# A change to a kernel

A Trainium2 kernel in Tile for eight cores. Each change is traced through the code before it is run; then its result is given, and at the end why.

## The inputs

From the reference program:

~~~python
kernel_name = 'mk_adj_preln_d1_adj_512_c73bf2'
_drawn_inputs = setup_float32
def setup_float32(seed: int = 0):
    np.random.seed(seed)
    _w = jnp.asarray
    def _rec_inputs():
        import jax
        import jax.numpy as jnp
        _gk = jax.random.key(0)
        x = -0.0002928 + 1 * jax.random.normal(jax.random.fold_in(_gk, 1), (16, 1024, 512), jnp.float32)
        _w = (1.0 + jnp.arange(1024, dtype=jnp.float32)) ** -0.5
        _w = _w / _w.mean()
        _pij = jnp.clip(0.0078125 * _w[:, None] * _w[None, :], 0.0, 1.0)
        _a = jax.random.uniform(jax.random.fold_in(_gk, 2), (1024, 1024)) < _pij
        _a = jnp.logical_or(_a, jnp.eye(1024, dtype=bool))
        _af = _a.astype(jnp.float32)
        adj = _af
        return x, adj
    x, adj = _rec_inputs()
    def _L0_gnn_setup():
        import jax, jax.numpy as jnp
        import numpy as np
        B, N, D = (4, 2048, 512)
        H, HD = (8, 64)
        key = jax.random.key(0)
        ks = jax.random.split(key, 6)
        x = jax.random.normal(ks[0], (B, N, D), dtype=jnp.float32)
        adj = (jax.random.uniform(ks[1], (N, N)) < 0.1).astype(jnp.float32)
        adj = jnp.maximum(adj, jnp.eye(N, dtype=jnp.float32))
        s = 0.02
        Wq = jax.random.normal(ks[2], (D, H * HD), dtype=jnp.float32) * s
        Wk = jax.random.normal(ks[3], (D, H * HD), dtype=jnp.float32) * s
        Wv = jax.random.normal(ks[4], (D, H * HD), dtype=jnp.float32) * s
        bq = jnp.zeros((H * HD,), dtype=jnp.float32)
        bk = jnp.zeros((H * HD,), dtype=jnp.float32)
        bv = jnp.zeros((H * HD,), dtype=jnp.float32)
        return {'x': x, 'adj': adj, 'Wq': Wq, 'bq': bq, 'Wk': Wk, 'bk': bk, 'Wv': Wv, 'bv': bv}
    _L0_gnn_all = _L0_gnn_setup()
    _L0_gnn_in = {k: v for k, v in _L0_gnn_all.items() if k in ('Wq', 'bq', 'Wk', 'bk', 'Wv', 'bv', )}
    del _L0_gnn_all
    return {
        "x": x,
        "adj": adj,
        "L0_gnn_Wq": _L0_gnn_in["Wq"],
        "L0_gnn_bq": _L0_gnn_in["bq"],
        "L0_gnn_Wk": _L0_gnn_in["Wk"],
        "L0_gnn_bk": _L0_gnn_in["bk"],
        "L0_gnn_Wv": _L0_gnn_in["Wv"],
        "L0_gnn_bv": _L0_gnn_in["bv"],
    }
def setup_float32(seed=0):
    import zlib
    import numpy as np
    out = dict(_drawn_inputs(seed))
    spreads = {'L0_gnn_bq': (0.0, 0.8), 'L0_gnn_bk': (0.0, 0.8), 'L0_gnn_bv': (0.0, 0.1)}
    factors = {'L0_gnn_Wq': 7.476, 'L0_gnn_Wk': 6.99}
    for name, (base, spread) in spreads.items():
        noise = np.random.default_rng([zlib.crc32(name.encode()), seed]).standard_normal(out[name].shape)
        drawn = base * np.exp(spread * noise) if base else spread * noise
        out[name] = jnp.asarray(drawn.astype(out[name].dtype))
    for name, factor in factors.items():
        out[name] = (out[name] * factor).astype(out[name].dtype)
    return out
def setup_inputs():
    return {k: jnp.asarray(v).astype(jnp.bfloat16) for k, v in setup_float32(0).items()}
~~~

## The kernel

This version passes the check below.

~~~python
import concourse.bass as bass
import concourse.tile as tile
from concourse import mybir
from concourse.masks import make_identity
from concourse.libnrt import PhysicalAddress, get_dma_mask_from_physical, logical_to_physical_core_id
ACT = mybir.ActivationFunctionType
ALU = mybir.AluOpType
BF = mybir.dt.bfloat16
F32 = mybir.dt.float32
ET = mybir.EngineType
def input_shard_spec():
    return {}
def kernel(tc, ins, outs):
    nc = tc.nc
    units = [(0, hp, qh * 512, 512) for hp in range(4) for qh in range(2)]
    units += [(1, hp, qh * 512, 512) for hh in ((0, 1), (2, 3)) for qh in range(2) for hp in hh][:6]
    units += [(1, hp, q0, 256) for q0 in (512, 768) for hp in (2, 3)]
    steps = [(u, i) for u, unit in enumerate(units) for i in range(unit[3] // 128)]
    first_step = [steps.index((u, 0)) for u in range(len(units))]
    pieces = [
        (0, range(0, 8), 0, 256),
        (0, range(0, 8), 256, 256),
        (1, range(0, 4), 0, 256),
        (1, range(4, 8), 0, 256),
        (1, range(0, 4), 256, 256),
        (1, range(4, 6), 256, 256),
        (1, range(6, 8), 256, 256),
    ]
    place = []
    for b, hp, q0, qn in units:
        for c, (pb, ts, c0, cn) in enumerate(pieces):
            if pb == b and q0 // 128 in ts and c0 <= hp * 128 < c0 + cn:
                r0 = q0 // 128 - ts[0]
                place.append((c, slice(r0, r0 + qn // 128), slice(hp * 128 - c0, hp * 128 - c0 + 128)))
    opens = {[p[0] for p in place].index(c) for c in range(len(pieces))}
    closes = {len(place) - 1 - [p[0] for p in place][::-1].index(c) for c in range(len(pieces))}
    with tc.sbuf_pool(name="flags", bufs=1) as fp:
        flags = fp.tile([128, 8], F32, name="flags")
        need = fp.tile([1, 1], mybir.dt.int32, name="need")
        fast_path(tc, ins, outs, units, steps, first_step, pieces, place, opens, closes, flags, need)
        bad = nc.values_load(need[0:1, 0:1], min_val=0, max_val=1)
        with tc.If(bad != 0):
            exact_path(tc, ins, outs)
def fast_path(tc, ins, outs, units, steps, first_step, pieces, place, opens, closes, flags, need):
    nc = tc.nc
    x, adj = ins["x"], ins["adj"]
    wq, wk, wv = ins["L0_gnn_Wq"], ins["L0_gnn_Wk"], ins["L0_gnn_Wv"]
    bq, bk, bv = ins["L0_gnn_bq"], ins["L0_gnn_bk"], ins["L0_gnn_bv"]
    out = outs[0]
    G, npieces = len(steps), len(pieces)
    with (
        tc.sbuf_pool(name="const", bufs=1) as cp,
        tc.sbuf_pool(name="work", bufs=1) as wp,
        tc.psum_pool(name="ps", bufs=1) as pp,
    ):
        lands = [
            nc.dram_tensor(f"land{c}", [8, 128, len(ts) * cn], BF, kind="Internal")[:]
            for c, (_, ts, _, cn) in enumerate(pieces)
        ]
        xs = cp.tile([128, 16, 512], BF, name="xs")
        wq_s = cp.tile([128, 4, 512], BF, name="wq_s")
        wk_s = cp.tile([128, 4, 512], BF, name="wk_s")
        wv_s = cp.tile([128, 4, 512], BF, name="wv_s")
        bqk = cp.tile([128, 2, 4], BF, name="bqk")
        bv_s = cp.tile([128, 512], BF, name="bv_s")
        ident = cp.tile([128, 128], BF, name="ident")
        neghalf = cp.tile([128, 4], F32, name="neghalf")
        bqk32 = cp.tile([128, 2, 4], F32, name="bqk32")
        hT = [cp.tile([128, 8, 4, 128], BF, name=f"hT{b}") for b in range(2)]
        hn1 = cp.tile([128, 8, 512], BF, name="hn1")
        QT = [cp.tile([128, 4, 1024], BF, name=f"QT{b}") for b in range(2)]
        KT = [cp.tile([128, 4, 1024], BF, name=f"KT{b}") for b in range(2)]
        V = [cp.tile([128, 8, 8, 65], BF, name=f"V{b}") for b in range(2)]
        maskT = cp.tile([128, 8, 1024], BF, name="maskT")
        sum_all = cp.tile([128, 128], F32, name="sum_all")
        mv = cp.tile([128, 16, 2], F32, name="mv")
        rstd = cp.tile([128, 16], F32, name="rstd")
        pid = nc.sync.partition_id()
        xv = x.rearrange("b (t p) d -> p (b t) d", p=128)[:, bass.ds(pid * 16, 16), :]
        wqv = wq.rearrange("(k p) n -> p k n", p=128)
        nc.scalar.dma_start(out=wq_s[:, 0:2, :], in_=wqv[:, 0:2, :])
        for t in range(4):
            nc.sync.dma_start(out=xs[:, t, :], in_=xv[:, t, :])
        nc.scalar.dma_start(out=wq_s[:, 2:4, :], in_=wqv[:, 2:4, :])
        nc.sync.dma_start(out=wk_s[:], in_=wk.rearrange("(k p) n -> p k n", p=128))
        nc.sync.dma_start(out=xs[:, 4:6, :], in_=xv[:, 4:6, :])
        nc.sync.dma_start(out=xs[:, 6:8, :], in_=xv[:, 6:8, :])
        nc.sync.dma_start(out=wv_s[:], in_=wv.rearrange("(k p) n -> p k n", p=128))
        nc.sync.dma_start_transpose(out=maskT[:, :, 0:512], in_=adj[0:512, :])
        nc.sync.dma_start_transpose(out=maskT[:, :, 512:1024], in_=adj[512:1024, :])
        for t in range(8, 16, 4):
            nc.sync.dma_start(out=xs[:, t : t + 4, :], in_=xv[:, t : t + 4, :])
        warm = cp.tile([128, 512], BF, name="warm")
        nc.vector.memset(warm[:], 0.0)
        nc.vector.memset(flags[:], 1.0)
        with tc.manual_schedule(engines={ET.Pool}):
            make_identity(nc, ident[:])
            nc.gpsimd.memset(neghalf[:], -0.5)
            with nc.allow_non_contiguous_dma("bias"):
                nc.gpsimd.dma_start(out=bqk[:, 0, :], in_=bq.rearrange("(h p) -> p h", p=128))
                nc.gpsimd.dma_start(out=bqk[:, 1, :], in_=bk.rearrange("(h p) -> p h", p=128))
        def ln_stats(ts):
            sts = []
            for n, t in enumerate(ts):
                st = wp.tile([128, 6], F32, name="st", bufs=4)
                sts.append(st)
                nc.vector.bn_stats(out=st[:], in_=xs[:, t, :])
                if n:
                    nc.vector.bn_aggr(out=mv[:, t - 1, :], in_=sts[n - 1][:])
            nc.vector.bn_aggr(out=mv[:, ts[-1], :], in_=sts[-1][:])
        def ln_rstd(ts):
            r, n = rstd[:, ts[0] : ts[-1] + 1], len(ts)
            nc.gpsimd.tensor_scalar(
                out=r, in0=mv[:, ts[0] : ts[-1] + 1, 1], scalar1=1e-5, scalar2=1.0, op0=ALU.add, op1=ALU.mult
            )
            nc.gpsimd.tensor_tensor(out=r, in0=r, in1=neghalf[:, :n], op=ALU.pow)
        def psum(tag, shape, dt):
            return pp.tile(shape, dt, name="f_" + tag, tag="S" if tag == "S" else "FP", bufs=3 if tag == "S" else 2)
        def ln_norm(t, hn):
            nc.vector.tensor_scalar(
                out=hn, in0=xs[:, t, :], scalar1=mv[:, t, 0:1], scalar2=rstd[:, t : t + 1],
                op0=ALU.subtract, op1=ALU.mult,
            )
        def ln_tile(tag, t, eng=1):
            hn = wp.tile([128, 512], BF, name="hn", bufs=4)
            ln_norm(t, hn[:])
            ln_turn(tag, t, hn, eng)
        def ln_turn(tag, t, hn, eng):
            ps = psum(tag, [128, 4, 128], BF)
            for d in range(4):
                nc.tensor.transpose(ps[:, d, :], hn[:, d * 128 : (d + 1) * 128], ident[:])
            relu(hT[0][:, t, :, :], ps[:], eng)
        def relu(dst, src, eng):
            if eng:
                nc.scalar.activation(dst, src, ACT.Relu)
            else:
                nc.vector.tensor_scalar(out=dst, in0=src, scalar1=0.0, scalar2=None, op0=ALU.max)
        def qk_tile(ps, which, t):
            w = wq_s if which == 0 else wk_s
            for d in range(4):
                nc.tensor.matmul(
                    ps[:, t * 128 : (t + 1) * 128], lhsT=w[:, d, 0:128], rhs=hT[0][:, t, d, :],
                    start=(t == 0 and d == 0), stop=(t == 3 and d == 3), skip_group_check=True,
                )
        def mask_ne(half, k0, n):
            m = maskT[:, k0 : k0 + n, half * 512 : (half + 1) * 512]
            nc.vector.tensor_scalar(out=m, in0=m, scalar1=0.0, scalar2=None, op0=ALU.not_equal)
        def bias_residual(t):
            nc.gpsimd.tensor_tensor(out=xs[:, t, :], in0=xs[:, t, :], in1=bv_s[:], op=ALU.add)
        def f_qk(tag, b, which, hp, half, eng=0):
            w = wq_s if which == 0 else wk_s
            ps = psum(tag, [128, 512], F32)
            for d in range(4):
                nc.tensor.matmul(
                    ps[:], lhsT=w[:, d, hp * 128 : (hp + 1) * 128], rhs=hT[b][:, 4 * half : 4 * half + 4, d, :],
                    start=(d == 0), stop=(d == 3),
                )
                if d == 1:
                    yield
            qk_out(ps, b, which, hp, half, eng)
        def qk_out(ps, b, which, hp, half, eng):
            dsl = (QT[b] if which == 0 else KT[b])[:, hp, half * 512 : (half + 1) * 512]
            if eng:
                nc.scalar.activation(dsl, ps[:], ACT.Identity, bias=bqk32[:, which, hp : hp + 1])
            else:
                nc.vector.tensor_scalar(
                    out=dsl, in0=ps[:], scalar1=bqk32[:, which, hp : hp + 1], scalar2=None, op0=ALU.add
                )
        def v_mms(ps, b, kt, ds=range(4)):
            for d in ds:
                nc.tensor.matmul(ps, lhsT=hT[b][:, kt, d, :], rhs=wv_s[:, d, :], start=(d == 0), stop=(d == 3))
        def v_out(ps, b, kt, eng):
            src = ps.rearrange("p (h d) -> p h d", h=8)
            if eng:
                nc.scalar.activation(V[b][:, kt, :, 0:64], src, ACT.Copy)
            else:
                nc.vector.tensor_copy(V[b][:, kt, :, 0:64], src)
        def f_v(tag, b, kt, eng=0):
            ps = psum(tag, [128, 512], F32)
            v_mms(ps[:], b, kt, (0, 1))
            yield
            v_mms(ps[:], b, kt, (2, 3))
            v_out(ps[:], b, kt, eng)
        P, pvt = {}, {}
        def s_step(g):
            u, i = steps[g]
            b, hp, q0, qn = units[u]
            P[(u, i)] = wp.tile([128, 2, 2, 512], BF, name="P", bufs=13)
            tiles = []
            n = 512 // qn
            for r in range(2):
                ps = psum("S", [128, 2, 512], F32)
                for k in range(n):
                    kt = (2 * i + r) * n + k
                    for j in range(2):
                        nc.tensor.matmul(
                            ps[:, j, k * qn : (k + 1) * qn],
                            lhsT=KT[b][64 * j : 64 * j + 64, hp, kt * 128 : (kt + 1) * 128],
                            rhs=QT[b][64 * j : 64 * j + 64, hp, q0 : q0 + qn],
                            start=(k == 0), stop=(k == n - 1), skip_group_check=True,
                        )
                tiles.append(ps)
            return tiles
        def exp_step(g, tiles, r):
            nc.scalar.activation(P[steps[g]][:, r, :, :], tiles[r][:], ACT.Exp, scale=0.125)
        def s_exp(g):
            tiles = s_step(g)
            for r in range(2):
                exp_step(g, tiles, r)
        def mask_step(g):
            u, i = steps[g]
            b, hp, q0, qn = units[u]
            Pt = P[(u, i)]
            if qn == 512:
                m = maskT[:, 2 * i : 2 * i + 2, q0 : q0 + qn].unsqueeze(2).broadcast_to([128, 2, 2, 512])
                nc.vector.tensor_tensor(out=Pt[:], in0=Pt[:], in1=m, op=ALU.mult)
                return
            for r in range(2):
                k0 = (2 * i + r) * 2
                m = maskT[:, k0 : k0 + 2, q0 : q0 + qn].unsqueeze(1).broadcast_to([128, 2, 2, qn])
                p = Pt[:, r].rearrange("p j (k q) -> p j k q", k=2)
                nc.vector.tensor_tensor(out=p, in0=p, in1=m, op=ALU.mult)
        def pv_step(n, tag):
            u, i = steps[n]
            b, hp, q0, qn = units[u]
            if qn == 512:
                j, half = divmod(i, 2)
                work = [(kt, j) for kt in range(4 * half, 4 * half + 4)]
                begin, end = half == 0, half == 1
            else:
                work = [(kt, j) for kt in range(4 * i, 4 * i + 4) for j in range(2)]
                begin, end = i == 0, i == 1
            if begin:
                pvt[u] = psum(tag, [128, 4, 65], F32)
            pv, w, nq = pvt[u], 512 // qn, qn // 128
            for m, (kt, j) in enumerate(work):
                Pt, r, k = P[(u, kt // (2 * w))], kt // w % 2, kt % w
                for qt in range(nq):
                    nc.tensor.matmul(
                        pv[:, qt if w == 1 else j * nq + qt, :],
                        lhsT=Pt[:, r, j, k * qn + qt * 128 : k * qn + (qt + 1) * 128],
                        rhs=V[b][:, kt, 2 * hp + j, :],
                        start=(begin and m == 0 and qt == 0), stop=(end and m == len(work) - 1 and qt == nq - 1),
                        skip_group_check=True,
                    )
            if end:
                epilogue(u, j if qn == 512 else None)
        tmps, stages, nrec = {}, {}, [0]
        def epilogue(u, j):
            b, hp, q0, qn = units[u]
            pv, nq = pvt[u], qn // 128
            if not j:
                tmps[u] = wp.tile([128, nq, 128], BF, name=f"tmp{nq}", bufs=2)
            tmp = tmps[u]
            sums = sum_all[:, nrec[0] : nrec[0] + 4]
            nrec[0] += 4
            nc.vector.tensor_scalar(out=sums, in0=pv[:, :, 64], scalar1=2.0**-110, scalar2=None, op0=ALU.max)
            rec = wp.tile([128, 4], F32, name="rec", bufs=2)
            nc.vector.reciprocal(out=rec[:], in_=sums)
            dst = tmp[:].rearrange("p t (j d) -> p j t d", j=2) if j is None else tmp[:, :, 64 * j : 64 * j + 64]
            src, rb = pv[:, :, 0:64], rec[:].unsqueeze(2).broadcast_to([128, 4, 64])
            if j is None:
                src, rb = (a.rearrange("p (j t) d -> p j t d", j=2) for a in (src, rb))
            nc.vector.tensor_tensor(out=dst, in0=src, in1=rb, op=ALU.mult)
            if j != 0:
                c, rows, cols = place[u]
                if u in opens:
                    _, ts, _, cn = pieces[c]
                    stages[c] = wp.tile([128, len(ts), cn], BF, name=f"stg{len(ts)}", bufs=2)
                eng = nc.vector if u >= 13 else nc.gpsimd
                t0 = b * 8 + q0 // 128
                eng.tensor_tensor(
                    out=stages[c][:, rows, cols], in0=tmp[:],
                    in1=xs[:, t0 : t0 + nq, hp * 128 : (hp + 1) * 128], op=ALU.add,
                )
                if u in closes:
                    send(c)
        outv = out.rearrange("(r b) (t p) d -> p r b t d", b=2, p=128)
        def engines8(ps, pd):
            mask = get_dma_mask_from_physical(ps, pd)
            picked = [e for e in range(16) if mask >> e & 1][-8:]
            return sum(1 << e for e in picked)
        def send(c):
            b, ts, c0, cn = pieces[c]
            n = len(ts)
            cols = slice(c0, c0 + cn)
            last = c == npieces - 1
            for arm in tc.SwitchCoreId([ET.Pool, ET.SP] + ([ET.Activation] if last else [])):
                rank = arm.logical % 8
                if rank == 0:
                    if c == 0:
                        cc.wait_entry_barrier(synchronizes=lands + [flags[:]])
                    nc.sync.dma_start(out=outv[:, 0, b, ts[0] : ts[-1] + 1, cols], in_=stages[c][:])
                    cc.wait_inc(cc.sems[c], 56, acquire=[lands[c]])
                    landv = lands[c].rearrange("r p (t d) -> p r t d", t=n)
                    for t in range(n):
                        (nc.scalar if last and t % 2 else nc.sync).dma_start(
                            out=outv[:, 1:8, b, ts[t], cols], in_=landv[:, 1:8, t, :]
                        )
                else:
                    dst = logical_to_physical_core_id(arm.logical - rank, arm.node_id_4, trn_type="TRN2")
                    pa = PhysicalAddress.from_phys(dst, node_id=arm.node_id_4)
                    cc.remote_dma(
                        lands[c][rank], stages[c][:].rearrange("p t d -> p (t d)"), remote_sem=cc.sems[c],
                        pid=pa.pnc, routing_id=pa.rid, dma_engine_mask=engines8(arm.pa.phys, dst),
                    )
        proj, seen = [], set()
        for u, (b, hp, q0, qn) in enumerate(units):
            g0, qh = first_step[u], q0 // 512
            for key, due in (((b, 0, hp, qh), g0 - 1), ((b, 1, hp, 0), g0 - 1), ((b, 1, hp, 1), g0 + 1)):
                if key not in seen and u:
                    proj.append((due, f_qk) + key)
                seen.add(key)
        proj.insert(0, (1, f_qk, 0, 1, 0, 1))
        for b in range(2):
            for kt in range(0 if b else 2, 8):
                proj.append((32 * b + 7.5 + (0.7 if kt > 3 else 0), f_v, b, kt))
        proj.sort(key=lambda p: p[0])
        proj = proj[1:]
        plan = {g: [[], []] for g in range(G + 3)}
        nf = 0
        for g in range(2, G):
            want = 3 * (g - 1) if g <= 8 else 21 + 1.52 * (g - 8) if g <= 40 else 69.64 + 1.0 * (g - 40)
            while nf < min(int(want), 2 * len(proj)):
                plan[g][0].append(nf)
                nf += 1
        for n in range(G):
            plan[n + 8 - sum(n >= m for m in (33, 39, 45, 51, 57, 59))][1].append(n)
        active = [None]
        on_act = set()
        for g in range(2, G):
            f = plan[g][0]
            for n in f:
                if n % 2 and (g < 9 and (n // 2) % 2 or 9 <= g < 20 or g >= 20 and n == f[0] and len(f) > 1):
                    on_act.add(n // 2)
        def do_fill(g, n):
            _, fn, *args = proj[n // 2]
            if n % 2 == 0:
                tag = "PV" if g < 8 and n // 2 % 2 else "F"
                active[0] = fn(tag, *args, int(n // 2 in on_act))
                next(active[0])
            else:
                for _ in active[0]:
                    pass
        def do_pv(n):
            pv_step(n, "F" if n >= G - 8 and steps[n][0] % 2 else "PV")
        def safe(dst, c0, c1):
            r = sum_all[:, c0:c1]
            lo = wp.tile([128, c1 - c0], F32, name=f"lo{c0}")
            nc.vector.tensor_scalar(out=lo[:], in0=r, scalar1=2.0**-100, scalar2=None, op0=ALU.is_ge)
            nc.vector.scalar_tensor_tensor(out=lo[:], in0=r, scalar=2.0**100, in1=lo[:], op0=ALU.is_le, op1=ALU.mult)
            nc.vector.tensor_reduce(out=dst, in_=lo[:], axis=mybir.AxisListType.X, op=ALU.min)
        def whole(gen):
            for _ in gen:
                pass
        def bn(t):
            st = wp.tile([128, 6], F32, name="st", bufs=4)
            nc.vector.bn_stats(out=st[:], in_=xs[:, t, :])
            return st
        def aggr(t, st):
            nc.vector.bn_aggr(out=mv[:, t, :], in_=st[:])
        with tc.manual_schedule(engines={ET.PE, ET.Activation, ET.DVE, ET.Pool}):
            wps = psum("F", [128, 512], F32)
            for n in range(21):
                nc.tensor.matmul(wps[:], lhsT=warm[:, 0:128], rhs=warm[:], start=True, stop=True)
            ln_stats([0, 1])
            ln_stats([2, 3])
            ln_rstd([0, 1])
            nc.gpsimd.tensor_copy(bqk32[:], bqk[:])
            ln_rstd([2, 3])
            nc.gpsimd.dma_start(out=bv_s[:], in_=bv.rearrange("(o n) -> o n", o=1).broadcast_to([128, 512]))
            hns = [wp.tile([128, 512], BF, name="hn", bufs=8) for t in range(8)]
            for t in range(4):
                ln_norm(t, hns[t][:])
            qps = psum("F", [128, 512], F32)
            kps = psum("PV", [128, 512], F32)
            for t in range(3):
                ln_turn("S", t, hns[t], int(t < 2))
            qk_tile(qps, 0, 0)
            qk_tile(kps, 1, 0)
            ln_turn("S", 3, hns[3], 0)
            for t in range(1, 4):
                qk_tile(qps, 0, t)
                qk_tile(kps, 1, t)
            qk_out(qps, 0, 0, 0, 0, 1)
            qk_out(kps, 0, 1, 0, 0, 1)
            ln_stats([4, 5])
            ln_rstd([4, 5])
            ln_stats([6, 7])
            ln_rstd([6, 7])
            for b in range(2):
                nc.gpsimd.memset(V[b][:, :, :, 64:65], 1.0)
            s_exp(0)
            s_exp(1)
            def turn2(tag, t):
                ps = psum(tag, [128, 2, 4, 128], BF)
                for r in range(2):
                    for d in range(4):
                        nc.tensor.transpose(ps[:, r, d, :], hns[t + r][:, d * 128 : (d + 1) * 128], ident[:])
                return ps
            for t in range(4, 8):
                ln_norm(t, hns[t][:])
            ps45 = turn2("F", 4)
            ps67 = turn2("PV", 6)
            relu(hT[0][:, 4:6, :, :], ps45[:], 0)
            relu(hT[0][:, 6:8, :, :], ps67[:], 0)
            vps = psum("S", [128, 2, 512], F32)
            v_mms(vps[:, 0, :], 0, 0)
            v_out(vps[:, 0, :], 0, 0, 1)
            whole(f_qk("F", 0, 1, 0, 1, 0))
            v_mms(vps[:, 1, :], 0, 1)
            v_out(vps[:, 1, :], 0, 1, 1)
            mask_ne(0, 0, 8)
            mask_step(0)
            cc = None
            for g in range(2, G + 1):
                fills, pvs = plan[g]
                if g < G:
                    tiles = s_step(g)
                    exp_step(g, tiles, 0)
                first = fills[:1] if fills and (fills[0] % 2 or len(fills) > 1) else []
                if not (first and first[0] % 2 == 0):
                    mask_step(g - 1)
                for n in first:
                    do_fill(g, n)
                if g < G:
                    exp_step(g, tiles, 1)
                if first and first[0] % 2 == 0:
                    mask_step(g - 1)
                for n in pvs:
                    do_pv(n)
                for n in fills[len(first) :]:
                    do_fill(g, n)
                if g == 2:
                    for t in range(8):
                        bias_residual(t)
                if g == 4:
                    mask_ne(1, 0, 8)
                if 6 <= g < 14:
                    ln_stats([g + 2])
                    if g % 2:
                        ln_rstd([g + 1, g + 2])
                if g in (9, 11, 13, 15):
                    ln_norm(g - 1, hn1[:, g - 9, :])
                    ln_norm(g, hn1[:, g - 8, :])
                if g in (12, 16):
                    t0 = g - 12
                    h2 = hn1[:, t0 : t0 + 4, :].rearrange("p t d -> p (t d)")
                    nc.vector.tensor_scalar(out=h2, in0=h2, scalar1=0.0, scalar2=None, op0=ALU.max)
                    nc.sync.dma_start_transpose(
                        out=hT[1][:, t0 : t0 + 4, :, :].rearrange("p t d q -> p (t d) q"), in_=h2
                    )
                if 16 <= g < 24:
                    bias_residual(g - 8)
                if g == 18:
                    ctx = tc.collective(replica_groups=[list(range(8))], shared_outs=lands + [flags[:]], sems=npieces + 1)
                    cc = ctx.__enter__()
            flags_mine = cp.tile([128, 2], F32, name="flags_mine")
            for g in range(G + 1, G + 3):
                for n in plan[g][1]:
                    do_pv(n)
                if g == G + 1:
                    safe(flags_mine[:, 0:1], 0, 120)
            safe(flags_mine[:, 1:2], 120, 128)
            mine = cp.tile([128, 1], F32, name="mine")
            nc.vector.tensor_tensor(out=mine[:], in0=flags_mine[:, 0:1], in1=flags_mine[:, 1:2], op=ALU.mult)
            for arm in tc.SwitchCoreId([ET.Pool]):
                rank = arm.logical % 8
                if rank == 0:
                    cc.wait_inc(cc.sems[npieces], 56, acquire=[flags[:]])
                    nc.gpsimd.tensor_copy(flags[:, 0:1], mine[:])
                else:
                    dst = logical_to_physical_core_id(arm.logical - rank, arm.node_id_4, trn_type="TRN2")
                    pa = PhysicalAddress.from_phys(dst, node_id=arm.node_id_4)
                    cc.remote_dma(
                        flags[:, rank : rank + 1], mine[:], remote_sem=cc.sems[npieces],
                        pid=pa.pnc, routing_id=pa.rid, dma_engine_mask=engines8(arm.pa.phys, dst),
                    )
            worst = cp.tile([128, 1], F32, name="worst")
            nc.vector.tensor_reduce(out=worst[:], in_=flags[:], axis=mybir.AxisListType.X, op=ALU.min)
            ones = cp.tile([128, 1], F32, name="ones")
            nc.vector.memset(ones[:], 1.0)
            nps = psum("F", [1, 1], F32)
            nc.tensor.matmul(nps[:], lhsT=worst[:], rhs=ones[:], start=True, stop=True)
            nc.vector.tensor_scalar(out=need[:], in0=nps[:], scalar1=127.5, scalar2=None, op0=ALU.is_lt)
        ctx.__exit__(None, None, None)
def exact_path(tc, ins, outs):
    nc = tc.nc
    x, adj, out = ins["x"], ins["adj"], outs[0]
    with (
        tc.sbuf_pool(name="ex", bufs=1) as cp,
        tc.sbuf_pool(name="ew", bufs=2) as wp,
        tc.psum_pool(name="ep", bufs=1) as pp,
    ):
        ident = cp.tile([128, 128], F32, name="eident")
        make_identity(nc, ident[:])
        identb = cp.tile([128, 128], BF, name="eidentb")
        nc.vector.tensor_copy(identb[:], ident[:])
        neghalf = cp.tile([128, 8], F32, name="eneghalf")
        nc.vector.memset(neghalf[:], -0.5)
        w, bias = [], []
        for k in "qkv":
            wb = cp.tile([128, 4, 512], BF, name=f"ewb{k}")
            nc.sync.dma_start(out=wb[:], in_=ins[f"L0_gnn_W{k}"].rearrange("(k p) n -> p k n", p=128))
            wf = cp.tile([128, 4, 512], F32, name=f"ew{k}")
            nc.vector.tensor_copy(wf[:], wb[:])
            w.append(wf)
            bb = cp.tile([128, 512], BF, name=f"eb{k}")
            nc.sync.dma_start(
                out=bb[:], in_=ins[f"L0_gnn_b{k}"].rearrange("(o n) -> o n", o=1).broadcast_to([128, 512])
            )
            bias.append(bb)
        adj_s = cp.tile([128, 8, 1024], BF, name="eadj")
        nc.sync.dma_start(out=adj_s[:], in_=adj.rearrange("(t p) k -> p t k", p=128))
        hidden = cp.tile([128, 8, 1024], F32, name="ehidden")
        nc.vector.tensor_scalar(
            out=hidden[:], in0=adj_s[:], scalar1=0.0, scalar2=-1.0e9, op0=ALU.is_equal, op1=ALU.mult
        )
        with tc.For_i(0, 16, 1) as b:
            xb = cp.tile([128, 8, 512], BF, name="exb")
            xd = x[bass.ds(b, 1), :, :].rearrange("o (t p) d -> p (o t) d", p=128)
            od = out[bass.ds(b, 1), :, :].rearrange("o (t p) d -> p (o t) d", p=128)
            nc.sync.dma_start(out=xb[:], in_=xd)
            hT = cp.tile([128, 4, 1024], F32, name="ehT")
            QKT = [cp.tile([128, 4, 1024], F32, name=f"eT{i}") for i in range(2)]
            V = cp.tile([128, 8, 512], BF, name="eV")
            res = cp.tile([128, 8, 512], BF, name="eres")
            def flip(src, dst):
                ps = pp.tile([128, 4, 128], F32, name="etp")
                for d in range(4):
                    nc.tensor.transpose(ps[:, d, :], src[:, d * 128 : (d + 1) * 128], ident[:])
                nc.vector.tensor_copy(dst, ps[:])
            for t in range(8):
                st = wp.tile([128, 6], F32, name="est")
                mv = wp.tile([128, 2], F32, name="emv")
                nc.vector.bn_stats(out=st[:], in_=xb[:, t, :])
                nc.vector.bn_aggr(out=mv[:], in_=st[:])
                r = wp.tile([128, 1], F32, name="er")
                nc.gpsimd.tensor_scalar(out=r[:], in0=mv[:, 1:2], scalar1=1e-5, scalar2=1.0, op0=ALU.add, op1=ALU.mult)
                nc.gpsimd.tensor_tensor(out=r[:], in0=r[:], in1=neghalf[:, 0:1], op=ALU.pow)
                h = wp.tile([128, 512], F32, name="eh")
                nc.vector.tensor_scalar(
                    out=h[:], in0=xb[:, t, :], scalar1=mv[:, 0:1], scalar2=r[:], op0=ALU.subtract, op1=ALU.mult
                )
                nc.vector.tensor_scalar(out=h[:], in0=h[:], scalar1=0.0, scalar2=None, op0=ALU.max)
                flip(h, hT[:, :, t * 128 : (t + 1) * 128])
            for t in range(8):
                for i in range(3):
                    ps = pp.tile([128, 512], F32, name="eps")
                    for d in range(4):
                        nc.tensor.matmul(
                            ps[:], lhsT=hT[:, d, t * 128 : (t + 1) * 128], rhs=w[i][:, d, :],
                            start=(d == 0), stop=(d == 3),
                        )
                    if i == 2:
                        nc.vector.tensor_tensor(out=V[:, t, :], in0=ps[:], in1=bias[i][:], op=ALU.add)
                    else:
                        y = wp.tile([128, 512], F32, name="ey")
                        nc.vector.tensor_tensor(out=y[:], in0=ps[:], in1=bias[i][:], op=ALU.add)
                        flip(y, QKT[i][:, :, t * 128 : (t + 1) * 128])
            for h in range(8):
                hp, rows = h // 2, slice(64 * (h % 2), 64 * (h % 2) + 64)
                for t in range(8):
                    ps = pp.tile([128, 2, 512], F32, name="esc")
                    for half in range(2):
                        nc.tensor.matmul(
                            ps[:, half, :], lhsT=QKT[0][rows, hp, t * 128 : (t + 1) * 128],
                            rhs=QKT[1][rows, hp, half * 512 : (half + 1) * 512], start=True, stop=True,
                        )
                    sc = wp.tile([128, 1024], F32, name="es")
                    nc.vector.scalar_tensor_tensor(
                        out=sc[:], in0=ps[:].rearrange("p a b -> p (a b)"), scalar=0.125, in1=hidden[:, t, :],
                        op0=ALU.mult, op1=ALU.add,
                    )
                    m = wp.tile([128, 1], F32, name="em")
                    nc.vector.tensor_reduce(out=m[:], in_=sc[:], axis=mybir.AxisListType.X, op=ALU.max)
                    nc.vector.tensor_scalar(out=m[:], in0=m[:], scalar1=-1.0, scalar2=None, op0=ALU.mult)
                    p = wp.tile([128, 1024], BF, name="ep")
                    total = wp.tile([128, 1], F32, name="etot")
                    nc.scalar.activation(p[:], sc[:], ACT.Exp, bias=m[:], accum_out=total[:])
                    pT = wp.tile([128, 8, 128], BF, name="epT")
                    pps = pp.tile([128, 8, 128], BF, name="epp")
                    for k in range(8):
                        nc.tensor.transpose(pps[:, k, :], p[:, k * 128 : (k + 1) * 128], identb[:])
                    nc.vector.tensor_copy(pT[:], pps[:])
                    ops = pp.tile([128, 64], F32, name="eo")
                    for k in range(8):
                        nc.tensor.matmul(
                            ops[:], lhsT=pT[:, k, :], rhs=V[:, k, h * 64 : (h + 1) * 64], start=(k == 0), stop=(k == 7)
                        )
                    nc.vector.reciprocal(out=total[:], in_=total[:])
                    nc.vector.scalar_tensor_tensor(
                        out=res[:, t, h * 64 : (h + 1) * 64], in0=ops[:], scalar=total[:, 0:1],
                        in1=xb[:, t, h * 64 : (h + 1) * 64], op0=ALU.mult, op1=ALU.add,
                    )
            nc.sync.dma_start(out=od, in_=res[:])
~~~

## The check

Each version is built for the chip and then run in the instruction-level simulator with its race detector on. The run must end, and the outputs must be finite and agree with the reference within bounds. A version can fail by a data race, a semaphore race, a deadlock, NaN or inf, wrong values, a read of memory that it has not written, or a refusal by the build. The simulator fills memory that was never written with NaN and refuses most reads of bytes that still belong to an earlier tile. Tile gives a tile its slot at its first write; tiles of one tag take their slots in the order in which the code first writes them, while other ready work may be reordered; a deadlock over slots is found when the kernel is built.

## Change 1, to the kernel above

~~~diff
--- before.py
+++ after.py
@@ -13,8 +13,8 @@
 def kernel(tc, ins, outs):
     nc = tc.nc
     units = [(0, hp, qh * 512, 512) for hp in range(4) for qh in range(2)]
-    units += [(1, hp, qh * 512, 512) for hh in ((0, 1), (2, 3)) for qh in range(2) for hp in hh][:6]
-    units += [(1, hp, q0, 256) for q0 in (512, 768) for hp in (2, 3)]
+    units += [(1, hp, qh * 512, 512) for qh in range(2) for hp in (0, 1)]
+    units += [(1, hp, q0, 256) for q0 in range(0, 1024, 256) for hp in (2, 3)]
     steps = [(u, i) for u, unit in enumerate(units) for i in range(unit[3] // 128)]
     first_step = [steps.index((u, 0)) for u in range(len(units))]
     pieces = [
@@ -22,18 +22,24 @@
         (0, range(0, 8), 256, 256),
         (1, range(0, 4), 0, 256),
         (1, range(4, 8), 0, 256),
-        (1, range(0, 4), 256, 256),
+        (1, range(0, 2), 256, 256),
+        (1, range(2, 4), 256, 256),
         (1, range(4, 6), 256, 256),
-        (1, range(6, 8), 256, 256),
+        (1, range(6, 7), 256, 256),
+        (1, range(7, 8), 256, 256),
     ]
     place = []
     for b, hp, q0, qn in units:
+        own = range(q0 // 128, (q0 + qn) // 128)
+        hits = []
         for c, (pb, ts, c0, cn) in enumerate(pieces):
-            if pb == b and q0 // 128 in ts and c0 <= hp * 128 < c0 + cn:
-                r0 = q0 // 128 - ts[0]
-                place.append((c, slice(r0, r0 + qn // 128), slice(hp * 128 - c0, hp * 128 - c0 + 128)))
-    opens = {[p[0] for p in place].index(c) for c in range(len(pieces))}
-    closes = {len(place) - 1 - [p[0] for p in place][::-1].index(c) for c in range(len(pieces))}
+            both = [t for t in own if t in ts]
+            if pb == b and both and c0 <= hp * 128 < c0 + cn:
+                hits.append((c, both[0] - own[0], len(both), both[0] - ts[0], hp * 128 - c0))
+        place.append(hits)
+    order = [(c, u) for u, hits in enumerate(place) for c, *_ in hits]
+    opens = {c: min(u for d, u in order if d == c) for c in range(len(pieces))}
+    closes = {c: max(u for d, u in order if d == c) for c in range(len(pieces))}
     with tc.sbuf_pool(name="flags", bufs=1) as fp:
         flags = fp.tile([128, 8], F32, name="flags")
         need = fp.tile([1, 1], mybir.dt.int32, name="need")
@@ -207,6 +213,14 @@
             tiles = s_step(g)
             for r in range(2):
                 exp_step(g, tiles, r)
+        def mask_half(g, r, rows=slice(0, 256), heads=range(2), eng=None):
+            u, i = steps[g]
+            b, hp, q0, qn = units[u]
+            k0, n = (2 * i + r) * 2, rows.stop - rows.start
+            h0, nh = heads[0], len(heads)
+            m = maskT[:, k0 : k0 + 2, q0 + rows.start : q0 + rows.stop].unsqueeze(1).broadcast_to([128, nh, 2, n])
+            p = P[(u, i)][:, r, h0 : h0 + nh].rearrange("p j (k q) -> p j k q", k=2)[:, :, :, rows]
+            (eng or nc.vector).tensor_tensor(out=p, in0=p, in1=m, op=ALU.mult)
         def mask_step(g):
             u, i = steps[g]
             b, hp, q0, qn = units[u]
@@ -215,11 +229,17 @@
                 m = maskT[:, 2 * i : 2 * i + 2, q0 : q0 + qn].unsqueeze(2).broadcast_to([128, 2, 2, 512])
                 nc.vector.tensor_tensor(out=Pt[:], in0=Pt[:], in1=m, op=ALU.mult)
                 return
-            for r in range(2):
-                k0 = (2 * i + r) * 2
-                m = maskT[:, k0 : k0 + 2, q0 : q0 + qn].unsqueeze(1).broadcast_to([128, 2, 2, qn])
-                p = Pt[:, r].rearrange("p j (k q) -> p j k q", k=2)
-                nc.vector.tensor_tensor(out=p, in0=p, in1=m, op=ALU.mult)
+            if g == G - 1:
+                mask_half(g, 0)
+                for k in range(2):
+                    mask_half(g, 1, slice(128 * k, 128 * k + 128))
+            elif g >= G - 6:
+                mask_half(g, 0)
+                mask_half(g, 1, heads=[0])
+                mask_half(g, 1, heads=[1], eng=nc.gpsimd)
+            else:
+                mask_half(g, 0)
+                mask_half(g, 1)
         def pv_step(n, tag):
             u, i = steps[n]
             b, hp, q0, qn = units[u]
@@ -230,6 +250,20 @@
             else:
                 work = [(kt, j) for kt in range(4 * i, 4 * i + 4) for j in range(2)]
                 begin, end = i == 0, i == 1
+            if u == len(units) - 1:
+                if begin:
+                    pvt[u] = [psum("S", [128, 2, 65], F32) for _ in range(2)]
+                for qt in range(2):
+                    for m, (kt, j) in enumerate(work):
+                        nc.tensor.matmul(
+                            pvt[u][qt][:, j, :],
+                            lhsT=P[(u, kt // 4)][:, kt // 2 % 2, j, kt % 2 * 256 + qt * 128 : kt % 2 * 256 + (qt + 1) * 128],
+                            rhs=V[b][:, kt, 2 * hp + j, :], start=(begin and m == 0), stop=(end and m == len(work) - 1),
+                            skip_group_check=True,
+                        )
+                    if end:
+                        last_half(pvt[u][qt], qt)
+                return
             if begin:
                 pvt[u] = psum(tag, [128, 4, 65], F32)
             pv, w, nq = pvt[u], 512 // qn, qn // 128
@@ -263,18 +297,34 @@
                 src, rb = (a.rearrange("p (j t) d -> p j t d", j=2) for a in (src, rb))
             nc.vector.tensor_tensor(out=dst, in0=src, in1=rb, op=ALU.mult)
             if j != 0:
-                c, rows, cols = place[u]
-                if u in opens:
-                    _, ts, _, cn = pieces[c]
-                    stages[c] = wp.tile([128, len(ts), cn], BF, name=f"stg{len(ts)}", bufs=2)
-                eng = nc.vector if u >= 13 else nc.gpsimd
                 t0 = b * 8 + q0 // 128
-                eng.tensor_tensor(
-                    out=stages[c][:, rows, cols], in0=tmp[:],
-                    in1=xs[:, t0 : t0 + nq, hp * 128 : (hp + 1) * 128], op=ALU.add,
+                for c, r0, n, s0, c0 in place[u]:
+                    nc.gpsimd.tensor_tensor(
+                        out=stage(u, c)[:, s0 : s0 + n, c0 : c0 + 128], in0=tmp[:, r0 : r0 + n, :],
+                        in1=xs[:, t0 + r0 : t0 + r0 + n, hp * 128 : (hp + 1) * 128], op=ALU.add,
+                    )
+                    if u == closes[c]:
+                        send(c)
+        def stage(u, c):
+            if u == opens[c]:
+                _, ts, _, cn = pieces[c]
+                stages[c] = wp.tile([128, len(ts), cn], BF, name=f"stg{len(ts)}", bufs=2)
+            return stages[c]
+        def last_half(pv, k):
+            b, hp, q0, _ = units[-1]
+            c, r0, _, _, c0 = place[-1][k]
+            sums = sum_all[:, nrec[0] : nrec[0] + 2]
+            nrec[0] += 2
+            nc.vector.tensor_scalar(out=sums, in0=pv[:, :, 64], scalar1=2.0**-110, scalar2=None, op0=ALU.max)
+            rec = wp.tile([128, 2], F32, name="rec2", bufs=2)
+            nc.vector.reciprocal(out=rec[:], in_=sums)
+            t, d0 = b * 8 + q0 // 128 + r0, hp * 128
+            for j in range(2):
+                nc.vector.scalar_tensor_tensor(
+                    out=stages[c][:, 0, c0 + 64 * j : c0 + 64 * j + 64], in0=pv[:, j, 0:64], scalar=rec[:, j : j + 1],
+                    in1=xs[:, t, d0 + 64 * j : d0 + 64 * j + 64], op0=ALU.mult, op1=ALU.add,
                 )
-                if u in closes:
-                    send(c)
+            send(c)
         outv = out.rearrange("(r b) (t p) d -> p r b t d", b=2, p=128)
         def engines8(ps, pd):
             mask = get_dma_mask_from_physical(ps, pd)
@@ -343,7 +393,7 @@
                 for _ in active[0]:
                     pass
         def do_pv(n):
-            pv_step(n, "F" if n >= G - 8 and steps[n][0] % 2 else "PV")
+            pv_step(n, "F" if n >= G - 16 and steps[n][0] % 2 else "PV")
         def safe(dst, c0, c1):
             r = sum_all[:, c0:c1]
             lo = wp.tile([128, c1 - c0], F32, name=f"lo{c0}")
@@ -419,7 +469,7 @@
                     tiles = s_step(g)
                     exp_step(g, tiles, 0)
                 first = fills[:1] if fills and (fills[0] % 2 or len(fills) > 1) else []
-                if not (first and first[0] % 2 == 0):
+                if not (first and first[0] % 2 == 0) and g < G:
                     mask_step(g - 1)
                 for n in first:
                     do_fill(g, n)
@@ -427,6 +477,8 @@
                     exp_step(g, tiles, 1)
                 if first and first[0] % 2 == 0:
                     mask_step(g - 1)
+                if g == G - 1:
+                    mask_step(g)
                 for n in pvs:
                     do_pv(n)
                 for n in fills[len(first) :]:
~~~

### Trace

1. The diff, hunk by hunk.
- `units`: batch 1 becomes four 512-wide units (hp 0, 1), then eight 256-wide units (hp 2, 3). This moves `steps`, `first_step`, and the dues in `proj`.
- `pieces`: seven become nine. `place` holds a list of hits per unit; `opens` and `closes` become dicts keyed by piece.
- `mask_half`: new; works on `P` and `maskT`, with the engine selectable.
- `mask_step`: 256-wide units are split, with GpSimd taking part from `G - 6` on.
- `pv_step`: the last unit uses two tiles of tag S.
- Epilogue: `stage` and `last_half` are new, with `rec2` and `sum_all` columns.
- `do_pv`: tag F alternates from `G - 16`.
- Main loop: `mask_step(63)` moves into trip 63.

2. Step table. There are 8 + 4 = 12 wide units of 4 steps (48 steps) and 8 narrow ones of 2 steps (16), so G = 64 as before. First steps: u=8 at 32, u=9 at 36, u=10 at 40, u=11 at 44, u=12 (hp 2, q0 0) at 48, u=13 (hp 3, q0 0) at 50, u=14 at 52, u=15 at 54, u=16 (hp 2, q0 512) at 56, u=17 at 58, u=18 at 60, u=19 at 62. In the old list hp 3 of batch 1 first appeared at step 52; it now appears at 50.

3. Pieces. Do the hits match the units? u=12 (tiles 0-1, hp 2) hits piece 4 at columns 0:128, and u=13 closes it. u=14/15 use piece 5 and u=16/17 piece 6. u=18 (tiles 6-7) hits pieces 7 and 8, one row each, and opens both; u=19 finds both in `last_half` through `place[-1][k]`. `stg1` has two tiles in two slots. `stg2` has three tiles in two slots; the third, opened at u=16, waits for the send of piece 4, issued at u=13. `lands` and `sems=npieces + 1` scale with `len(pieces)`. This closes.

4. `sum_all`. Wide units make 12 × 2 × 4 = 96 columns, seven narrow ones 28, which gives 124, and `last_half` 2 × 2 = 4, total 128. Is 0:120 written when `safe` reads it? Step n = 63 is planned at 63 + 8 - 6 = 65 = G + 1, so every pv step precedes the `safe` call in that trip. Closed.

5. The last unit in PSUM. S has 3 slots of 2 banks and FP 2 of 1 bank: 8 banks, unchanged. `[128, 2, 65]` F32 is 520 bytes, so each tile sits in one bank. The two j groups share a bank with `start` only on m = 0, so j = 1 meets clear bits and overwrites, as the Trainium skill's PSUM page describes for disjoint columns. `last_half` runs on VectorE with one tensor from PSUM and a pointer scalar from SBUF, which is legal.

6. Masks. At g = 63 there are no fills, so `mask_step(62)` runs early, then `mask_step(63)` after both halves of exp 63; at g = 64 the guard `g < G` skips the call. Each step is masked once. GpSimd touches only `P` and `maskT`, both SBUF. Closed.

7. Projections. Earlier starts for hp 3 raise a question: is each Q and K block written before `s_step` reads it? The dues come from `first_step`: `((b, 0, hp, qh), g0 - 1), ((b, 1, hp, 0), g0 - 1), ((b, 1, hp, 1), g0 + 1)`. Batch 0 gives 16 - 3 = 13 entries (u=0 is skipped), batch 1 gives 16, and V gives 6 + 8. The inserted due-1 entry sorts first and is dropped by `proj[1:]`. Total 43 entries, 86 halves.

8. Sorted indices. Batch 0 with its V takes 0..18. Batch 1 with due below 49: hp 0 three, hp 1 three, V eight, Q half 1 of hp 0 and hp 1 two, Q and K0 of hp 2 two; that is 18, indices 19..36. Due 49, in insertion order: K half 1 of hp 2 (u=12) is 37, Q of hp 3 is 38, K half 0 of hp 3 is 39. Then 40 is K half 1 of hp 3 (due 51), 41 is Q hp 2 half 1 (55), 42 is Q hp 3 half 1 (57). The due itself does not place a fill; it only sorts.

9. Placement. Fills follow `69.64 + 1.0 * (g - 40)` for g above 40, a line the diff leaves alone. Entry k is complete when `nf` reaches 2k + 2.
- Entry 36: 74 halves, g = 45; needed at 48. Good.
- Entry 37: 76 halves, g = 47 (76.64); needed at 49. Good.
- Entry 38: 78 halves, g = 49 (78.64); needed at 50. Good.
- Entry 39: 80 halves. At g = 50 the formula gives 79.64, so 79; only n = 78 is planned there. n = 79 falls in g = 51 (80.64).
- Entry 40: 82 halves, g = 53; needed at 51.
- Entries 41 and 42: g = 55 and g = 57; needed at 56 and 58. Good.

10. What trip 50 does. `tiles = s_step(g)` comes first in the trip. steps[50] = (13, 0): b = 1, hp = 3, qn = 256, n = 2, so kt = 0..3. The matmul takes `lhsT=KT[b][64 * j : 64 * j + 64, hp, kt * 128 : (kt + 1) * 128]`, that is `KT[1][:, 3, 0:512]`. The only writer of those bytes is `qk_out` for entry 39, reached when the generator is finished by n = 79 in trip 51. In trip 50 n = 78 is an even single fill, so `first` is empty and even its two matmuls come after `s_step(50)`.

11. Could scheduling put the write first? `tc.manual_schedule(engines={ET.PE, ...})` holds PE, Activation and DVE to the code's order, and a write traced after the read is ordered behind it as write-after-read. So no race results; the read gets what was there before. `KT[1]` has its slot by then from earlier hp writes in a `bufs=1` pool, but the hp 3 part has never been written.

12. The second instance: `s_step(51)` reads kt 4..7 of hp 3, columns 512:1024, written by entry 40 only in trip 53. In the old list hp 3 had its K0 due at step 52 and K1 at 54, which the fills at 51 and 53 just met; starting two steps earlier and covering four kt per step breaks both.

13. Weighing. The late K projection for hp 3 of batch 1 is certain on every core and every schedule, at step 50, well before the tail changes run. Those closed. The expected result is a read of never-written SBUF in `KT[1]`; its NaN fill would next pass into the scores and the Exp, so a report as NaN is the near alternative.

Verdict before the run: it reads memory that it has not written, or goes out of bounds (chance of passing: 4 in 100).

### Result

The version read memory that it had not written, or went out of bounds.

~~~text
concourse.bass_interp.WorkerFailure: Worker process crashed during simulation: 1 (exit code 1), 2 (exit code 1), 3 (exit code 1), 4 (exit code 1), 5 (exit code 1), 6 (exit code 1), 7 (exit code 1), 8 (exit code 1)
Worker 1 raised RuntimeError: Attempt to read data for sbuf tensor KT1_123 (id: 23) accessed memory that's uninitialized
(The other workers' errors are in this exception's `raised`, and on stderr.)
~~~

## Trying a fix

Steps 10 and 12 found this: `KT1_123` in the message is `KT[1]`, read by `s_step(50)` and `s_step(51)` before entries 39 and 40. A repair through the fill budget alone must plan 80 halves by trip 49 and 82 by trip 50. The slope after `g = 40` places them while keeping the new units.

~~~diff
--- before.py
+++ after.py
@@ -371,5 +371,5 @@
         nf = 0
         for g in range(2, G):
-            want = 3 * (g - 1) if g <= 8 else 21 + 1.52 * (g - 8) if g <= 40 else 69.64 + 1.0 * (g - 40)
+            want = 3 * (g - 1) if g <= 8 else 21 + 1.52 * (g - 8) if g <= 40 else 69.64 + 1.25 * (g - 40)
             while nf < min(int(want), 2 * len(proj)):
                 plan[g][0].append(nf)
~~~

The new line gives 80.89 at trip 49 and 82.14 at trip 50, so entries 39 and 40 end before their readers; every other entry only moves earlier, and all 86 halves end by trip 54. At most one fill and one PV tile are open, which the two FP slots hold. The remaining risk is a fault in the new tail, in `last_half`, the sends or the GpSimd masks, that the crash hid. Chance of passing: 88 in 100.

The patched version passed the check.

The pass confirms that a steeper fill budget alone repairs the order, with the new units, pieces and tail kept; the patched version was not run on a chip. It cures the fault. "every other entry only moves earlier" is false: entries 0 to 34 stay in their trips, and none moves later. It gives up fills in trips 55 to 57.

## Why change 1 failed

The deciding rule is that `due` only sorts, while `want` and the place of `s_step(g)` ahead of the fills settle whether a block is written before its read. The code gives this. The original kernel was protected by its wide units: the first reads of hp 3's two K halves came in steps 52 and 54.

A chip would be harmed too (not run): the scores would use bytes from before the K projection wrote them.

The trace in hindsight. The forecast was right, by the real cause. Steps 9, 10 and 12 decided it, and they hold. Step 1 is wrong in one detail: GpSimd shares the masking only in steps 58 to 62, since `mask_step` treats `g == G - 1` apart and masks step 63 on VectorE alone.

Step 11 took the effect of `manual_schedule` without a printed definition; the reported uninitialized read fits it. The result also settles step 13's doubt about NaN: the read itself was refused.

The pass of the patched version agrees with the trace's finding that the tail changes were sound, though no run tested them one by one.

To carry over. When work units are reordered or narrowed in a software-pipelined kernel, recompute for each projected block the trip in which the fill budget finishes it and the first trip that reads it; a due value that only sorts the queue guarantees nothing.
